# Transformer block: causal attention and ternary gated feed-forward over four batches

A Trainium2 kernel in raw Bass, and a series of changes to it. Each change is traced through the code, then its result is given.

`order` builds one list, `STEPS`, and the engines work through it, each doing its own part of a step: PE the products and transposes, ACT the copies to fp16 high halves, Exp and Tanh, DVE most low halves, reductions and residual sums, Pool the constants, powers and block sums, SP the DMAs. Attention runs in 16 slots (four batches by four groups of four heads); `q_stack` and `k_stack` rotate through three buffers holding 96 rows of split halves, with the row maximum and its constant in rows 96 and 97. General products share four PSUM banks in turn, guarded by `work_full` and `work_free`, while scores and probabilities have two banks each with their own counters. `maxima` reduces each slot's ten units in 16 pieces into `row_max`, and `probs_` subtracts that maximum inside its matmul. Counting semaphores carry every order between engines, and also between dependent instructions of one engine.

## The inputs

The reference program's inputs, by name, type and shape:

~~~text
L0_attn_x: float32 [4, 512, 512]
L0_attn_Wqkv: float32 [512, 1536]
L0_attn_Wo: float32 [512, 512]
L0_ffn_w1: float32 [1365, 512]
L0_ffn_w3: float32 [1365, 512]
L0_ffn_w2: float32 [512, 1365]
~~~

## The kernel

This version passes the check below. Parts that the changes do not touch are left out, as marked.

~~~python
from contextlib import ExitStack
import concourse.bass as bass
from concourse import mybir
F32 = mybir.dt.float32
F16 = mybir.dt.float16
ACT = mybir.ActivationFunctionType
ALU = mybir.AluOpType
AX_X = mybir.AxisListType.X
RMAX = bass.bass_isa.ReduceOp.max
RADD = bass.bass_isa.ReduceOp.add
P = 128
D = 512
S = 512
BATCHES = 4
HD = 32
HEADS = D // HD
HG = P // HD
GROUPS = HEADS // HG
SLOTS = BATCHES * GROUPS
KC = D // P
ST = S // P
HIDDEN = int(2 * D * 4 / 3)
HC = -(-HIDDEN // P)
HLAST = HIDDEN - (HC - 1) * P
EPS = 1e-5
NORM_SCALE = 16.0
WEIGHT_TOP = 64.0
QK_SHRINK = 1.0 / 128
V_SHRINK = 1.0 / 16
MAX_UNIT = 32768.0
MASK = -1e30
LOWEST = -3e38
ROUND = 1.5 * 2.0 ** 23
G_SHRINK = 1.0 / 4096
NW = 4
STACKS = 3
STACK_ROWS = {"q": ("hi", "lo", "hi"), "k": ("hi", "hi", "lo")}
UNITS = []
for pair in range(HG // 2):
    h = 2 * pair
    UNITS += [[(h, 3, 0, 512)], [(h, 2, 0, 384), (h, 0, 384, 128)],
              [(h, 1, 0, 256), (h + 1, 1, 256, 256)],
              [(h + 1, 3, 0, 512)], [(h + 1, 2, 0, 384), (h + 1, 0, 384, 128)]]
NU = len(UNITS)
PIECES = NU // 2
BEFORE = [sum(len(unit) for unit in UNITS[:u]) for u in range(NU + 1)]
NP = BEFORE[NU]
SELECTS = 6
ADDS = 6
WEIGHTS = ("w1", "w3", "w2")
LAG = 3
PARTS = 4
def part(m, j):
    if m == "w2":
        return j, j + 1, HIDDEN
    return 3 * j, min(HC, 3 * j + 3), D
def chunks_under(m, j):
    _, end, cols = part(m, j)
    return -(-end * cols // D)
def spread(anchors, fillers):
    total, laid, out = sum(w for w, _ in fillers), 0.0, []
    rest = list(fillers)
    for j, anchor in enumerate(anchors):
        out += anchor
        while rest and laid + rest[0][0] / 2 <= total * (j + 1) / len(anchors):
            w, steps = rest.pop(0)
            laid += w
            out += steps
    for _, steps in rest:
        out += steps
    return out
def preparation():
    out = [[("weight_sum", WEIGHTS[0], j)] for j in range(PARTS)] + [[], []]
    for m, after in zip(WEIGHTS, WEIGHTS[1:] + (None,)):
# ... lines 75 to 85 left out
        if after:
            out[-LAG].append(("weight_load", after, PARTS - 1))
            out[-2].append(("weight_sum", after, 2))
            out += [[("weight_sum", after, 3)], [], []]
    return [(1.0, steps) for steps in out]
def ffn_up(b):
    out = []
    for c in range(HC):
        out += [(1.7, [("gate", b, c)]), (1.7, [("lin", b, c)])]
    return out
def next_x(b):
    out = [(0.4, [("stats_x", b, i)]) for i in range(ST)]
    out += [(0.4, [("norm_x", b, i)]) for i in range(ST)]
    out += [(0.4, [("xt", b, i)]) for i in range(ST)]
    return out + [(0.0, [("x_load", b + 1)])]
def merged(a, b):
    at = [((n + 0.5) / len(part_), k, x) for k, part_ in enumerate((a, b)) for n, x in enumerate(part_)]
    return [x for _, _, x in sorted(at, key=lambda t: t[:2])]
def slot(s, early, late):
    front = [[("scores", s + 1, 0)], [("scores", s + 1, 1)]] if s + 1 < SLOTS else [[]]
    o = spread(front, early)
    if s:
        o += [("values", s - 1), ("sums", s - 1)]
    back = []
    for p in range(PIECES):
        back.append([("probs", s, p)])
        if s + 1 < SLOTS and p + 2 < PIECES:
            back.append([("scores", s + 1, p + 2)])
        if s + 1 < SLOTS and p == 3:
            back.append([("max_row", s + 1)])
    return o + spread(back, late)
def qk(s):
    return [(2.5, [("q", s)]), (2.5, [("k", s)])] if s < SLOTS else []
def order():
    o = [("stats_x", 0, i) for i in range(ST)] + [("norm_x", 0, i) for i in range(ST)]
    o += [("xt", 0, i) for i in range(ST)] + [("x_load", 1)]
    o += [("weight_scale",), ("split", 0), ("split", 1), ("q", 0), ("k", 0), ("split", 2), ("split", 3)]
# ... lines 123 to 131 left out
    for s in range(SLOTS):
# ... lines 133 to 136 left out
        elif g == 0:
            late += [(2.5, [("v", b, i)]) for i in range(2)]
            late += [(2.5, [("project", b - 1, i), ("stats_y", b - 1, i)]) for i in range(ST)]
            late += [(2.5, [("v", b, 2), ("norm_y", b - 1, 0)]), (0.4, [("yt", b - 1, 0), ("norm_y", b - 1, 1)]),
                     (2.5, [("v", b, 3)]), (0.4, [("yt", b - 1, 1), ("norm_y", b - 1, 2)]),
                     (0.4, [("yt", b - 1, 2), ("norm_y", b - 1, 3)]), (0.4, [("yt", b - 1, 3)])]
            ups = ffn_up(b - 1)
        elif g == 1:
            late += ups[:10]
        elif g == 2:
            late += ups[10:]
        else:
            downs = 2 if b == BATCHES - 1 else ST
            late += [(4.7, [("down", b - 1, i)] + ([("res_load", b, i - 1)] if i else [])) for i in range(downs)]
            late.append((0.0, [("res_load", b, downs - 1)]))
        if g == 1 and b + 1 < BATCHES:
            late = merged(late, next_x(b + 1))
        o += slot(s, early, late)
    b = BATCHES - 1
    o += [("down", b - 1, 2), ("values", SLOTS - 1), ("sums", SLOTS - 1), ("down", b - 1, 3),
          ("res_load", b, 2), ("res_load", b, 3)]
    for i in range(ST):
        o += [("project", b, i), ("stats_y", b, i)]
        if i:
            o.append(("norm_y", b, i - 1))
        if i > 1:
            o.append(("yt", b, i - 2))
    o += [("norm_y", b, ST - 1), ("yt", b, ST - 2), ("yt", b, ST - 1)]
    for _, steps in ffn_up(b):
        o += steps
    return o + [("down", b, i) for i in range(ST)]
STEPS = order()
def numbered(*kinds):
    return {step: n for n, step in enumerate(s for s in STEPS if s[0] in kinds)}
WORK = numbered("xt", "yt", "q", "k", "v", "max_row", "project", "gate", "lin", "down", "weight_turn", "sums", "values")
HALF = numbered("xt", "yt", "q", "k", "max_row")
SPLIT = numbered("split", "wo_split")
assert sorted(s for s in STEPS if s[0] == "xt") == [("xt", b, i) for b in range(BATCHES) for i in range(ST)]
def bank_of(step):
    return WORK[step] % NW
def turn_of(step):
    return WORK[step] // NW + 1
def split_columns(j):
    if j == 2 * GROUPS:
        return slice(2 * D, 3 * D)
    g, k = divmod(j, 2)
    return slice(k * D + g * P, k * D + (g + 1) * P)
def build(nc, x, wqkv, wo, w1, w3, w2, out):
# ... lines 185 to 189 left out
    with ExitStack() as ctx:
        def sb(name, shape, dt):
            return ctx.enter_context(nc.sbuf_tensor(name, shape, dt))
        def psum(name, shape, dt):
            return ctx.enter_context(nc.psum_tensor(name, shape, dt))
        def sem(name):
            return ctx.enter_context(nc.semaphore(name))
# ... lines 197 to 200 left out
        t_up = {m: sb(f"{m}_ternary", [P, KC, HIDDEN], F16) for m in ("w1", "w3")}
        t_down = sb("w2_ternary", [P, HC, D], F16)
        ident = sb("ident", [P, P], F32)
        ident16 = sb("ident16", [P, P], F16)
        mask = sb("mask", [P, S], F32)
        ones = sb("ones", [P, HD], F32)
        neg_half = sb("neg_half", [P, ST], F32)
        scalars = sb("scalars", [P, 64], F32)
        xn = sb("xn", [P, ST, D], F32)
        yn = sb("yn", [P, 2, D], F32)
        x_res = sb("x_res", [P, ST, D], F32)
        xt_hi = sb("xt_hi", [P, KC, S], F16)
        xt_lo = sb("xt_lo", [P, KC, S], F16)
        v_sb = sb("v_sb", [P, ST, D], F32)
        half = {(n, part_): sb(f"{n}_{part_}", [P, S], F16) for n in "qk" for part_ in ("hi", "lo")}
        q_stack = [sb(f"q_stack{i}", [P, HG, S], F16) for i in range(STACKS)]
        k_stack = [sb(f"k_stack{i}", [P, HG, S], F16) for i in range(STACKS)]
        spill = {key: nc.dram_tensor("_".join(key) + "_spill", [P, S], F16, kind="Internal").ap() for key in half}
        masked = sb("masked", [P, 2, S], F16)
        row_max = sb("row_max", [P, HG, ST], F32)
        max_hi = sb("max_hi", [HG * ST, P], F16)
        max_lo = sb("max_lo", [HG * ST, P], F16)
        probs = sb("probs", [P, NU, 512], F32)
        added = sb("added", [P, HG, S - P], F32)
        o_sb = sb("o_sb", [P, S], F32)
        ot_hi = sb("ot_hi", [P, GROUPS, S], F16)
        ot_lo = sb("ot_lo", [P, GROUPS, S], F16)
        stats = {n: sb(f"{n}_stats", [P, ST, 6], F32) for n in "xy"}
        mean_var = {n: sb(f"{n}_mean_var", [P, ST, 2], F32) for n in "xy"}
        var_eps = {n: sb(f"{n}_var_eps", [P, ST], F32) for n in "xy"}
        rstd = {n: sb(f"{n}_rstd", [P, ST], F32) for n in "xy"}
        RAW = HC * D
        late = sb("late", [P, 36864 // 4], F32)
        g_hi = late[:, 0:HC * S // 2].bitcast(F16).rearrange("p (c s) -> p c s", c=HC)
        g_lo = late[:, HC * S // 2:HC * S].bitcast(F16).rearrange("p (c s) -> p c s", c=HC)
        yt_hi = late[:, RAW:RAW + 1024].bitcast(F16).rearrange("p (c s) -> p c s", c=KC)
        yt_lo = late[:, RAW + 1024:RAW + 2048].bitcast(F16).rearrange("p (c s) -> p c s", c=KC)
# ... lines 238 to 246 left out
        def chunk_views(m, c):
            cols = P if c < HC - 1 else HLAST
            if m == "w2":
                return [t.rearrange("p (k n) -> p k n", k=ST)[:, :, c * P:c * P + cols]
                        for t in (raw[m], nat[:, 0:ST * HIDDEN])]
            return raw[m][:, c * D:(c + 1) * D], nat[:, c * D:(c + 1) * D]
        def raw_part(m, j):
            a, z, cols = part(m, j)
            return raw[m][:, a * cols:z * cols]
        def scalar(i, n=1):
            return scalars[:, i:i + n]
# ... lines 258 to 262 left out
        half_s = {"w1": 20, "w3": 21, "w2": 22}
        inv_s = {"w1": 23, "w3": 24, "w2": 25}
        neg_round = 26
        work = [psum(f"work{i}", [P, 512], F32) for i in range(NW)]
        score_bank = [psum(f"score_bank{i}", [P, 512], F32) for i in range(2)]
        prob_bank = [psum(f"prob_bank{i}", [P, 512], F32) for i in range(2)]
        x_loaded = [sem(f"x_loaded{i}") for i in range(ST)]
        res_loaded = [sem(f"res_loaded{i}") for i in range(ST)]
        wqkv_loaded = [sem(f"wqkv_loaded{i}") for i in range(KC)]
        wo_loaded = sem("wo_loaded")
        raw_loaded = [sem(f"raw_loaded{j}") for j in range(PARTS)]
        out_stored = [sem(f"out_stored{i}") for i in range(ST)]
        spilled = {key: sem("_".join(key) + "_spilled") for key in half}
        stacked = {n: [sem(f"{n}_stacked{i}") for i in range(STACKS)] for n in "qk"}
        max_placed = [sem(f"max_placed{i}") for i in range(STACKS)]
        stats_done = {n: sem(f"{n}_stats_done") for n in "xy"}
        aggr_done = {n: sem(f"{n}_aggr_done") for n in "xy"}
        var_done = {n: sem(f"{n}_var_done") for n in "xy"}
        rstd_done = {n: sem(f"{n}_rstd_done") for n in "xy"}
        norm_done = {n: sem(f"{n}_norm_done") for n in "xy"}
        work_full = [sem(f"work_full{i}") for i in range(NW)]
        work_free = [sem(f"work_free{i}") for i in range(NW)]
        half_done = sem("half_done")
        score_full = sem("score_full")
        score_free = sem("score_free")
        prob_full = sem("prob_full")
        prob_free = sem("prob_free")
# ... lines 290 to 314 left out
        def full(engine, step):
            engine.wait_ge(work_full[bank_of(step)], turn_of(step))
        def emptied(engine, step):
            engine.wait_ge(work_free[bank_of(step)], turn_of(step))
        block = ctx.enter_context(nc.Block())
        @block.sync
        def _(sp):
            for i in range(ST):
                sp.dma_start(xn[:, i, :], x_v[0, :, i, :]).then_inc(x_loaded[i], 16)
            for c in range(KC):
                sp.dma_start(wqkv_raw[:, c, :], wqkv_v[:, c, :]).then_inc(wqkv_loaded[c], 16)
            sp.dma_start(wo_raw, wo_v).then_inc(wo_loaded, 16)
            for i in range(ST):
                sp.dma_start(x_res[:, i, :], x_v[0, :, i, :]).then_inc(res_loaded[i], 16)
            def x_load(b):
                if b == BATCHES:
                    return
                for i in range(ST):
                    full(sp, ("xt", b - 1, i))
                    sp.dma_start(xn[:, i, :], x_v[b, :, i, :]).then_inc(x_loaded[i], 16)
            def place(step):
                n, s = step
                dst = (q_stack if n == "q" else k_stack)[s % STACKS]
                emptied(sp, step)
                for part_ in ("hi", "lo"):
                    sp.dma_start(spill[n, part_], half[n, part_][:]).then_inc(spilled[n, part_], 16)
                if s >= STACKS:
                    sp.wait_ge(prob_full, NU * (s - STACKS + 1))
                elif n == "k":
                    sp.wait_ge(unit_rows_set, s + 1)
                for part_ in ("hi", "lo"):
                    sp.wait_ge(spilled[n, part_], 16 * (s + 1))
                    for j in [j for j, at in enumerate(STACK_ROWS[n]) if at == part_]:
                        sp.dma_start(dst[j * HD:(j + 1) * HD, :, :],
                                     spill[n, part_].rearrange("(h d) s -> d h s", h=HG)).then_inc(stacked[n][s % STACKS], 16)
            def max_row(step):
                s = step[1]
                emptied(sp, step)
                for j, src in enumerate((max_hi, max_lo)):
                    dst = q_stack[s % STACKS][3 * HD + j:3 * HD + j + 1, :, :].rearrange("o h (t q) -> o (h t) q", q=P)
                    sp.dma_start(dst, src[:]).then_inc(max_placed[s % STACKS], 16)
            def down(step):
                _, b, i = step
                emptied(sp, step)
                sp.dma_start(out_v[b, :, i, :], x_res[:, i, :]).then_inc(out_stored[i], 16)
            def res_load(b, i):
                sp.wait_ge(out_stored[i], 16 * b)
                sp.dma_start(x_res[:, i, :], x_v[b, :, i, :]).then_inc(res_loaded[i], 16)
            def weight_load(m, j):
                n = WEIGHTS.index(m)
                a, z, _ = part(m, j)
                if n == 0:
                    sp.wait_ge(weights_split, 2 * GROUPS + 1)
                    if j == PARTS - 1:
                        sp.wait_ge(pad_zeroed, 1)
                else:
                    sp.wait_ge(ternary_done, HC * (n - 1) + chunks_under(m, j))
                if m == "w2":
                    sp.dma_start(raw_down[:, a:z, :],
# ... lines 374 to 378 left out
                if z == HC:
                    sp.dma_start(raw_rows[0:HLAST, HC - 1, :], w_dram[m][(HC - 1) * P:HIDDEN, :]).then_inc(raw_loaded[j], 16)
            for step in STEPS:
                if step[0] == "x_load":
# ... lines 383 to 393 left out
            for i in range(ST):
                sp.wait_ge(out_stored[i], 16 * BATCHES)
        @block.gpsimd
        def _(pool):
            pool.memset(ident[:], 0.0).then_inc(zeroed, 1)
            pool.memset(neg_half[:], -0.5).then_inc(zeroed, 1)
            pool.wait_ge(zeroed, 2)
            pool.affine_select(out=ident[:], in_=ident[:], compare_op=ALU.not_equal, fill=1.0, base=0,
                               pattern=[[-1, P]], channel_multiplier=1).then_inc(ident_made, 1)
            def power(n, b, i):
                pool.wait_ge(var_done[n], ST * b + i + 1)
                pool.tensor_tensor(rstd[n][:, i:i + 1], var_eps[n][:, i:i + 1], neg_half[:, 0:1],
                                   ALU.pow).then_inc(rstd_done[n], 1)
            def all_reduce(dst, src, op, n=1):
                pool.partition_all_reduce(scalar(dst, n), scalar(src, n), P, op).then_inc(reduced, 1)
            def constants():
                pool.memset(mask[:], 0.0).then_inc(zeroed, 1)
                pool.memset(ident16[:], 0.0).then_inc(zeroed, 1)
                pool.memset(ones[:], 1.0).then_inc(consts_done, 1)
                pool.wait_ge(zeroed, 4)
                pool.affine_select(out=mask[:, S - P:S], in_=mask[:, S - P:S], compare_op=ALU.is_ge, fill=MASK, base=0,
                                   pattern=[[-1, P]], channel_multiplier=1).then_inc(mask_made, 1)
                pool.affine_select(out=ident16[:], in_=ident16[:], compare_op=ALU.not_equal, fill=1.0, base=0,
                                   pattern=[[-1, P]], channel_multiplier=1).then_inc(consts_done, 1)
                for t in k_stack:
                    pool.memset(t[:], MAX_UNIT).then_inc(unit_rows_set, 1)
            def weight_scale():
                pool.wait_ge(wmax_done, 1)
                all_reduce(wmax_all, wmax_all, RMAX)
            def wo_scale_():
                pool.wait_ge(wmax_done, 2)
                all_reduce(womax_all, womax_all, RMAX)
            def select(s, pair):
                u = 5 * pair
                pool.wait_ge(prob_free, NU * s + u + 5)
                blocks = probs[:, u:u + 5, :].rearrange("p u (k c) -> p (u k) c", c=P)
                for first, step_, n in ((0, 4, 5), (7, 3, 2), (19, 1, 1)):
                    view = blocks[:, first:first + step_ * (n - 1) + 1:step_, :]
# ... lines 432 to 436 left out
                pool.tensor_tensor(sums, probs[:, u:u + 4:3, P:S], probs[:, u + 1:u + 5:3, 0:S - P],
                                   ALU.add).then_inc(added_done, 1)
                pool.wait_ge(added_done, n + 1)
                pool.tensor_tensor(sums[:, :, P:3 * P], sums[:, :, P:3 * P],
                                   probs[:, u + 2, :].rearrange("p (h c) -> p h c", h=2), ALU.add).then_inc(added_done, 1)
                pool.wait_ge(added_done, n + 2)
                pool.tensor_tensor(sums[:, :, 2 * P:3 * P], sums[:, :, 2 * P:3 * P],
                                   probs[:, u + 1:u + 5:3, S - P:S], ALU.add).then_inc(added_done, 1)
            def values(s):
                pool.wait_ge(o_hi_done, s + 1)
                pool.tensor_tensor(ot_lo[:, s % GROUPS, :], o_sb[:], ot_hi[:, s % GROUPS, :],
                                   ALU.subtract).then_inc(o_lo_done, 1)
            def lin(b, c):
                m = P if c < HC - 1 else HLAST
                pool.wait_ge(g_hi_done, HC * b + c + 1)
                pool.tensor_tensor(g_lo[0:m, c, :], g32[c % 2][0:m, :], g_hi[0:m, c, :],
                                   ALU.subtract).then_inc(g_lo_done, 1)
            def weight_sum(m):
                pool.wait_ge(abs_summed, PARTS * (WEIGHTS.index(m) + 1))
                all_reduce(abs_part_all[m], abs_part[m], RADD, PARTS)
            def weight_round(m, c):
                if c == 0:
                    pool.wait_ge(inv_made, WEIGHTS.index(m) + 1)
                rows = HLAST if m != "w2" and c == HC - 1 else P
                src = chunk_views(m, c)[0][0:rows]
                pool.tensor_scalar(src, src, scalars[0:rows, inv_s[m]:inv_s[m] + 1], ROUND, ALU.mult,
                                   ALU.add).then_inc(rounded, 1)
            for step in STEPS:
                if step[0] == "stats_x":
# ... lines 466 to 485 left out
        def _(act):
            def split(step):
                cols = split_columns(step[1])
                if SPLIT[step] == 0:
                    act.wait_ge(w_scaled, 1)
                act.activation(wqkv_hi[:, :, cols], wqkv_raw[:, :, cols], ACT.Copy,
                               scale=scalar(w_scale)).then_inc(weights_hi, 1)
            def wo_split():
                act.wait_ge(w_scaled, 2)
                act.activation(wo_hi[:], wo_raw, ACT.Copy, scale=scalar(wo_scale)).then_inc(weights_hi, 1)
            def turned_high(step, dst):
                i = step[2]
                full(act, step)
                act.activation(dst[:, :, i * P:(i + 1) * P],
                               work[bank_of(step)][:].rearrange("p (c s) -> p c s", c=KC),
                               ACT.Copy).then_inc(half_done, 1)
            def qk_high(step):
                n, s = step
                if s:
                    for part_ in ("hi", "lo"):
                        act.wait_ge(spilled[n, part_], 16 * s)
                full(act, step)
                act.activation(half[n, "hi"][:], work[bank_of(step)][:], ACT.Copy, scale=QK_SHRINK).then_inc(half_done, 1)
            def v(step):
                full(act, step)
                act.activation(v_sb[:, step[2], :], work[bank_of(step)][:], ACT.Copy,
                               scale=V_SHRINK).then_inc(work_free[bank_of(step)], 1)
            def max_row(step):
                s = step[1]
                if s:
                    act.wait_ge(max_placed[(s - 1) % STACKS], 32 * ((s - 1) // STACKS + 1))
                full(act, step)
                act.activation(max_hi[:], work[bank_of(step)][0:HG * ST, 0:P], ACT.Copy,
                               scale=-1.0 / MAX_UNIT).then_inc(half_done, 1)
            def exp(s, p):
                for u in (2 * p, 2 * p + 1):
                    act.wait_ge(prob_full, NU * s + u + 1)
                    act.activation(probs[:, u, :], prob_bank[u % 2][:], ACT.Exp,
                                   scale=scalar(exp_scale)).then_inc(prob_free, 1)
            def values(s):
                emptied(act, ("values", s))
                act.activation(ot_hi[:, s % GROUPS, :], o_sb[:], ACT.Copy).then_inc(o_hi_done, 1)
            def gate(step):
                _, b, c = step
                m = P if c < HC - 1 else HLAST
                full(act, step)
                if c:
                    emptied(act, ("lin", b, c - 1))
                act.activation(sig[0:m, :], work[bank_of(step)][0:m, :], ACT.Tanh,
                               scale=scalars[0:m, tanh_scale:tanh_scale + 1]).then_inc(tanh_done, 1)
            def lin(step):
                c = step[2]
                m = P if c < HC - 1 else HLAST
                emptied(act, step)
                act.activation(g_hi[0:m, c, :], g32[c % 2][0:m, :], ACT.Copy).then_inc(g_hi_done, 1)
            def weight_sum(m, j):
                n = WEIGHTS.index(m)
                loads = 2 * (n + 1) - (m == "w2") if j == PARTS - 1 else n + 1
                act.wait_ge(raw_loaded[j], 16 * loads)
                src = raw_part(m, j)
                if PARTS * n + j:
                    act.wait_ge(abs_summed, PARTS * n + j)
                act.activation(magnitudes[:, 0:src.shape[1]], src, ACT.Abs,
                               accum_out=scalar(abs_part[m] + j)).then_inc(abs_summed, 1)
            def weight_ternary(m, c):
                act.wait_ge(rounded, HC * WEIGHTS.index(m) + c + 1)
                if c == 0:
                    if m == WEIGHTS[0]:
                        act.wait_ge(weights_split, len(SPLIT))
                        act.wait_ge(neg_round_set, 1)
                    else:
                        full(act, ("weight_turn", WEIGHTS[WEIGHTS.index(m) - 1], HC - 1))
                src, dst = chunk_views(m, c)
                act.activation(dst, src, ACT.Sign, bias=scalar(neg_round)).then_inc(ternary_done, 1)
            for step in STEPS:
                if step[0] == "xt":
# ... lines 562 to 587 left out
        def _(dve):
            steps_done = [0]
            def scalar_step(ins):
                steps_done[0] += 1
                ins.then_inc(setup, 1)
                dve.wait_ge(setup, steps_done[0])
            def statistics(n, b, src, i):
                dve.bn_stats(stats[n][:, i, :], src[:, i, :]).then_inc(stats_done[n], 1)
                dve.wait_ge(stats_done[n], ST * b + i + 1)
                dve.bn_aggr(mean_var[n][:, i, :], stats[n][:, i, :]).then_inc(aggr_done[n], 1)
                dve.wait_ge(aggr_done[n], ST * b + i + 1)
                dve.tensor_scalar(var_eps[n][:, i:i + 1], mean_var[n][:, i, 1:2], EPS, NORM_SCALE ** -2,
                                  ALU.add, ALU.mult).then_inc(var_done[n], 1)
            def norm(n, b, src, dst, i):
                dve.wait_ge(rstd_done[n], ST * b + i + 1)
                dve.tensor_scalar(dst, src[:, i, :], mean_var[n][:, i, 0:1], rstd[n][:, i:i + 1],
                                  ALU.subtract, ALU.mult).then_inc(norm_done[n], 1)
            dve.memset(scalar(neg_round), -ROUND).then_inc(neg_round_set, 1)
            def part_max(c):
                dve.wait_ge(wqkv_loaded[c], 16)
                dve.tensor_reduce(scalar(wmax_part + c), wqkv_raw[:, c, :], AX_X, ALU.max,
                                  apply_absolute_value=True).then_inc(part_max_done, 1)
            def weight_scale():
                dve.wait_ge(part_max_done, KC)
                dve.tensor_reduce(scalar(wmax_all), scalar(wmax_part, KC), AX_X, ALU.max).then_inc(wmax_done, 1)
                dve.wait_ge(reduced, 1)
                scalar_step(dve.tensor_scalar(scalar(tmp), scalar(wmax_all), 1e-30, 1.0 / WEIGHT_TOP, ALU.max, ALU.mult))
                dve.reciprocal(scalar(w_scale), scalar(tmp)).then_inc(w_scaled, 1)
                shrink = NORM_SCALE * QK_SHRINK
                scalar_step(dve.tensor_scalar(scalar(exp_scale), scalar(tmp), scalar(tmp), HD ** -0.5 / shrink ** 2,
                                              ALU.mult, ALU.mult))
            def split(step):
                cols = split_columns(step[1])
                dve.wait_ge(weights_hi, SPLIT[step] + 1)
                dve.scalar_tensor_tensor(wqkv_lo[:, :, cols], wqkv_raw[:, :, cols], scalar(w_scale),
                                         wqkv_hi[:, :, cols], ALU.mult, ALU.subtract).then_inc(weights_split, 1)
            def wo_scale_():
                dve.wait_ge(wo_loaded, 16)
                dve.tensor_reduce(scalar(womax_all), wo_raw.rearrange("p c n -> p (c n)"), AX_X, ALU.max,
                                  apply_absolute_value=True).then_inc(wmax_done, 1)
                dve.wait_ge(reduced, 2)
                scalar_step(dve.tensor_scalar(scalar(womax_all), scalar(womax_all), 1e-30, 1.0 / WEIGHT_TOP, ALU.max, ALU.mult))
                dve.reciprocal(scalar(wo_scale), scalar(womax_all)).then_inc(w_scaled, 1)
                scalar_step(dve.tensor_scalar(scalar(project_scale), scalar(womax_all), scalar(tmp),
                                              1.0 / (NORM_SCALE * V_SHRINK), ALU.mult, ALU.mult))
            def wo_split(step):
                dve.wait_ge(weights_hi, SPLIT[step] + 1)
                dve.scalar_tensor_tensor(wo_lo[:], wo_raw, scalar(wo_scale), wo_hi[:],
                                         ALU.mult, ALU.subtract).then_inc(weights_split, 1)
            def turned_low(step, hi, lo):
                i, bank = step[2], bank_of(step)
                cols = slice(i * P, (i + 1) * P)
                dve.wait_ge(half_done, HALF[step] + 1)
                dve.tensor_tensor(lo[:, :, cols], work[bank][:].rearrange("p (c s) -> p c s", c=KC), hi[:, :, cols],
                                  ALU.subtract).then_inc(work_free[bank], 1)
            def qk_low(step):
                n, bank = step[0], bank_of(step)
                dve.wait_ge(half_done, HALF[step] + 1)
                dve.scalar_tensor_tensor(half[n, "lo"][:], work[bank][:], QK_SHRINK, half[n, "hi"][:],
                                         ALU.mult, ALU.subtract).then_inc(work_free[bank], 1)
            def max_row(step):
                bank = bank_of(step)
                dve.wait_ge(half_done, HALF[step] + 1)
                dve.scalar_tensor_tensor(max_lo[:], work[bank][0:HG * ST, 0:P], -1.0 / MAX_UNIT, max_hi[:],
                                         ALU.mult, ALU.subtract).then_inc(work_free[bank], 1)
            def maxima(s, p):
                if s == 0 and p == 0:
                    dve.wait_ge(mask_made, 1)
                for u in (2 * p, 2 * p + 1):
                    dve.wait_ge(score_full, NU * s + u + 1)
                    for j, (h, tile, off, n) in enumerate(UNITS[u]):
                        k = NP * s + BEFORE[u] + j
                        if k > 1:
                            dve.wait_ge(score_free, k - 1)
                        dve.tensor_tensor_reduce(masked[:, k % 2, 0:n], score_bank[u % 2][:, off:off + n],
                                                 mask[:, S - n:S], 1.0, LOWEST, ALU.add, ALU.max,
                                                 row_max[:, h, tile:tile + 1]).then_inc(score_free, 1)
            def sums(step):
                s, bank = step[1], bank_of(step)
                full(dve, step)
                if s:
                    dve.wait_ge(o_lo_done, s)
                dve.reciprocal(o_sb[:], work[bank][:]).then_inc(work_free[bank], 1)
                emptied(dve, step)
                before = ("values", s)
                bank = bank_of(before)
                full(dve, before)
                dve.tensor_tensor(o_sb[:], work[bank][:], o_sb[:], ALU.mult).then_inc(work_free[bank], 1)
            def project(step):
                _, b, i = step
                bank = bank_of(step)
                full(dve, step)
                dve.wait_ge(res_loaded[i], 16 * (b + 1))
                dve.scalar_tensor_tensor(x_res[:, i, :], work[bank][:], scalar(project_scale), x_res[:, i, :],
                                         ALU.mult, ALU.add).then_inc(work_free[bank], 1)
            def norm_y(b, i):
                if i > 1:
                    full(dve, ("yt", b, i - 2))
                elif b:
                    full(dve, ("yt", b - 1, i + 2))
                norm("y", b, x_res, yn[:, i % 2, :], i)
            def gate(step):
                _, b, c = step
                bank = bank_of(step)
                m = P if c < HC - 1 else HLAST
                dve.wait_ge(tanh_done, HC * b + c + 1)
                dve.scalar_tensor_tensor(sig[0:m, :], sig[0:m, :], 1.0, work[bank][0:m, :],
                                         ALU.add, ALU.mult).then_inc(work_free[bank], 1)
            def lin(step):
                _, b, c = step
                bank = bank_of(step)
                m = P if c < HC - 1 else HLAST
                full(dve, step)
                emptied(dve, ("gate", b, c))
                if HC * b + c >= 2:
                    dve.wait_ge(g_lo_done, HC * b + c - 1)
                dve.scalar_tensor_tensor(g32[c % 2][0:m, :], sig[0:m, :], G_SHRINK, work[bank][0:m, :],
                                         ALU.mult, ALU.mult).then_inc(work_free[bank], 1)
            def down(step):
                i, bank = step[2], bank_of(step)
                full(dve, step)
                dve.scalar_tensor_tensor(x_res[:, i, :], work[bank][:], scalar(down_scale), x_res[:, i, :],
                                         ALU.mult, ALU.add).then_inc(work_free[bank], 1)
            def weight_load(m, j):
                if m == "w1" and j == 0:
                    dve.wait_ge(weights_split, 2 * GROUPS + 1)
                    dve.memset(raw_rows[:, HC - 1, :], 0.0).then_inc(pad_zeroed, 1)
# ... lines 715 to 727 left out
            def weight_turn(step):
                _, m, c = step
                bank, cols = bank_of(step), P if c < HC - 1 else HLAST
                src = work[bank][:, 0:256].bitcast(F16).rearrange("p (k c) -> p k c", k=KC)
                full(dve, step)
                if m == "w2":
                    dst = t_down[0:cols, c, :].rearrange("p (k c) -> p k c", k=KC)
                    dve.tensor_copy(dst, src[0:cols, :, :]).then_inc(work_free[bank], 1)
                else:
                    dve.tensor_copy(t_up[m][:, :, c * P:c * P + cols], src[:, :, 0:cols]).then_inc(work_free[bank], 1)
# ... lines 738 to 785 left out
        def _(pe):
            pe.wait_ge(ident_made, 1)
            def open_work(step):
                bank = bank_of(step)
                if turn_of(step) > 1:
                    pe.wait_ge(work_free[bank], turn_of(step) - 1)
                return bank
            def products(bank, terms):
                for n, (lhs, rhs) in enumerate(terms):
                    last = pe.matmul(bank, lhs, rhs, start=(n == 0), stop=(n == len(terms) - 1))
                return last
            def split_terms(a_hi, a_lo, b_hi, b_lo):
                return [(a_hi, b_hi), (a_hi, b_lo), (a_lo, b_hi)]
            def turn(step, src, ready, n):
                bank = open_work(step)
                pe.wait_ge(ready, n)
                for c in range(KC):
                    last = pe.transpose(work[bank][:, c * P:(c + 1) * P], src[:, c * P:(c + 1) * P], ident[:])
                last.then_inc(work_full[bank], 1)
            def qk(step):
                n, s = step
# ... lines 807 to 818 left out
            def v(step):
                _, b, i = step
                bank = open_work(step)
                if b == 0 and i == 0:
                    pe.wait_ge(weights_split, SPLIT["split", 2 * GROUPS] + 1)
                rows = slice(i * P, (i + 1) * P)
                terms = []
                for c in range(KC):
                    terms += [(a[:, c, rows], w[:, c, 2 * D:3 * D])
                              for a, w in split_terms(xt_hi, xt_lo, wqkv_hi, wqkv_lo)]
                products(work[bank][:], terms).then_inc(work_full[bank], 1)
            def scores(s, p):
                if p == 0:
                    for n in "qk":
                        pe.wait_ge(stacked[n][s % STACKS], 16 * 3 * (s // STACKS + 1))
                q, k = q_stack[s % STACKS], k_stack[s % STACKS]
                for u in (2 * p, 2 * p + 1):
                    if NU * s + u >= 2:
                        pe.wait_ge(score_free, NP * s + BEFORE[u - 1] if u else NP * (s - 1) + BEFORE[NU - 1])
                    for h, tile, off, n in UNITS[u]:
                        last = pe.matmul(score_bank[u % 2][:, off:off + n], q[0:3 * HD, h, tile * P:(tile + 1) * P],
                                         k[0:3 * HD, h, 0:n], start=True, stop=True)
                    last.then_inc(score_full, 1)
            def max_row(step):
                bank = open_work(step)
                pe.wait_ge(score_free, NP * (step[1] + 1))
                pe.transpose(work[bank][0:HG * ST, 0:P], row_max[:].rearrange("p h t -> p (h t)"),
                             ident[:]).then_inc(work_full[bank], 1)
            def probs_(s, p):
                if p == 0:
                    if s < STACKS:
                        pe.wait_ge(unit_rows_set, s + 1)
                    pe.wait_ge(max_placed[s % STACKS], 32 * (s // STACKS + 1))
                q, k = q_stack[s % STACKS], k_stack[s % STACKS]
                rows = 3 * HD + 2
                for u in (2 * p, 2 * p + 1):
                    if NU * s + u >= 2:
                        pe.wait_ge(prob_free, NU * s + u - 1)
                    for h, tile, off, n in UNITS[u]:
                        kt = ST - 1 - tile
                        last = pe.matmul(prob_bank[u % 2][:, off:off + n], k[0:rows, h, kt * P:(kt + 1) * P],
                                         q[0:rows, h, S - n:S], start=True, stop=True)
                    last.then_inc(prob_full, 1)
            def values(step):
                s = step[1]
# ... lines 864 to 869 left out
                for kt in range(ST):
                    for h in range(HG):
# ... lines 872 to 874 left out
                        last = pe.matmul(work[bank][HD * h:HD * (h + 1), S - n:S], v_sb[:, kt, col:col + HD],
                                         probs[:, u, off:off + n], start=(kt == 0), stop=(kt == ST - 1),
                                         skip_group_check=True)
                last.then_inc(work_full[bank], 1)
            def sums(step):
                s = step[1]
                bank = open_work(step)
                if s == 0:
                    pe.wait_ge(consts_done, 2)
                pe.wait_ge(added_done, ADDS * (s + 1))
                for cols in (slice(0, P), slice(P, S)):
                    for h in range(HG):
                        src = probs[:, 5 * (h // 2) + 3 * (h % 2), cols] if cols.start == 0 else added[:, h, :]
                        last = pe.matmul(work[bank][HD * h:HD * (h + 1), cols], ones[:], src,
                                         start=True, stop=True, skip_group_check=True)
                last.then_inc(work_full[bank], 1)
            def project(step):
                _, b, i = step
                bank = open_work(step)
                if i == 0:
                    pe.wait_ge(o_lo_done, GROUPS * (b + 1))
                    if b == 0:
                        pe.wait_ge(weights_split, len(SPLIT))
                rows = slice(i * P, (i + 1) * P)
                terms = []
# ... lines 900 to 914 left out
            def down(step):
                _, b, i = step
                bank = open_work(step)
                for c in range(HC):
# ... lines 919 to 921 left out
                    for g in (g_hi, g_lo):
                        last = pe.matmul(work[bank][:], g[0:m, c, i * P:(i + 1) * P], t_down[0:m, c, :],
                                         start=(c == 0 and g is g_hi), stop=(c == HC - 1 and g is g_lo))
                last.then_inc(work_full[bank], 1)
            def weight_turn(step):
                _, m, c = step
# ... lines 928 to 933 left out
                for k in range(KC):
# ... lines 935 to 937 left out
                    else:
                        src = nat[:, c * D + k * P:c * D + (k + 1) * P]
                        last = pe.transpose(dst[:, k * P:(k + 1) * P], src, ident16[:])
                last.then_inc(work_full[bank], 1)
            for step in STEPS:
                if step[0] == "xt":
# ... lines 944 to 968 left out
_INS = ["L0_attn_x", "L0_attn_Wqkv", "L0_attn_Wo", "L0_ffn_w1", "L0_ffn_w3", "L0_ffn_w2"]
def kernel(**inputs):
# ... lines 971 to 975 left out
    for name in _INS:
        a = np.ascontiguousarray(inputs[name])
        arrays[f"in_{name}"] = a
        args.append(nc.dram_tensor(f"in_{name}", a.shape, mybir.dt.from_np(a.dtype), kind="ExternalInput").ap())
    out = nc.dram_tensor("out_y", (BATCHES, S, D), F32, kind="ExternalOutput").ap()
# ... lines 981 to 984 left out
~~~

## The check

Each version is built for the chip and then run in the instruction-level simulator with its race detector on. The run must end, and the outputs must be finite and agree with the reference within bounds. A version can fail by a data race (a PSUM bank conflict among them), a semaphore race, a deadlock, NaN or inf, wrong values, a read of memory that it has not written, or a refusal by the build. The simulator fills memory that was never written with NaN and refuses most reads of bytes that still belong to an earlier tile.

## Change 1, to the kernel above

~~~diff
--- before.py
+++ after.py
@@ -34,7 +34,6 @@
 G_SHRINK = 1.0 / 4096
 NW = 4
 STACKS = 3
-STACK_ROWS = {"q": ("hi", "lo", "hi"), "k": ("hi", "hi", "lo")}
 UNITS = []
 for pair in range(HG // 2):
     h = 2 * pair
@@ -95,12 +94,10 @@
     return out
 def next_x(b):
     out = [(0.4, [("stats_x", b, i)]) for i in range(ST)]
-    out += [(0.4, [("norm_x", b, i)]) for i in range(ST)]
-    out += [(0.4, [("xt", b, i)]) for i in range(ST)]
+    out += [(0.4, [("norm_x", b, 0)])]
+    for i in range(ST):
+        out.append((0.4, [("xt", b, i)] + ([("norm_x", b, i + 1)] if i + 1 < ST else [])))
     return out + [(0.0, [("x_load", b + 1)])]
-def merged(a, b):
-    at = [((n + 0.5) / len(part_), k, x) for k, part_ in enumerate((a, b)) for n, x in enumerate(part_)]
-    return [x for _, _, x in sorted(at, key=lambda t: t[:2])]
 def slot(s, early, late):
     front = [[("scores", s + 1, 0)], [("scores", s + 1, 1)]] if s + 1 < SLOTS else [[]]
     o = spread(front, early)
@@ -150,7 +147,7 @@
             late += [(4.7, [("down", b - 1, i)] + ([("res_load", b, i - 1)] if i else [])) for i in range(downs)]
             late.append((0.0, [("res_load", b, downs - 1)]))
         if g == 1 and b + 1 < BATCHES:
-            late = merged(late, next_x(b + 1))
+            late += next_x(b + 1)
         o += slot(s, early, late)
     b = BATCHES - 1
     o += [("down", b - 1, 2), ("values", SLOTS - 1), ("sums", SLOTS - 1), ("down", b - 1, 3),
@@ -215,7 +212,6 @@
         half = {(n, part_): sb(f"{n}_{part_}", [P, S], F16) for n in "qk" for part_ in ("hi", "lo")}
         q_stack = [sb(f"q_stack{i}", [P, HG, S], F16) for i in range(STACKS)]
         k_stack = [sb(f"k_stack{i}", [P, HG, S], F16) for i in range(STACKS)]
-        spill = {key: nc.dram_tensor("_".join(key) + "_spill", [P, S], F16, kind="Internal").ap() for key in half}
         masked = sb("masked", [P, 2, S], F16)
         row_max = sb("row_max", [P, HG, ST], F32)
         max_hi = sb("max_hi", [HG * ST, P], F16)
@@ -336,17 +332,14 @@
                 n, s = step
                 dst = (q_stack if n == "q" else k_stack)[s % STACKS]
                 emptied(sp, step)
-                for part_ in ("hi", "lo"):
-                    sp.dma_start(spill[n, part_], half[n, part_][:]).then_inc(spilled[n, part_], 16)
                 if s >= STACKS:
                     sp.wait_ge(prob_full, NU * (s - STACKS + 1))
                 elif n == "k":
                     sp.wait_ge(unit_rows_set, s + 1)
-                for part_ in ("hi", "lo"):
-                    sp.wait_ge(spilled[n, part_], 16 * (s + 1))
-                    for j in [j for j, at in enumerate(STACK_ROWS[n]) if at == part_]:
-                        sp.dma_start(dst[j * HD:(j + 1) * HD, :, :],
-                                     spill[n, part_].rearrange("(h d) s -> d h s", h=HG)).then_inc(stacked[n][s % STACKS], 16)
+                for j, part_ in enumerate(("hi", "lo", "hi") if n == "q" else ("hi", "hi", "lo")):
+                    for h in range(HG):
+                        sp.dma_start(dst[j * HD:(j + 1) * HD, h, :],
+                                     half[n, part_][h * HD:(h + 1) * HD, :]).then_inc(stacked[n][s % STACKS], 16)
             def max_row(step):
                 s = step[1]
                 emptied(sp, step)
@@ -502,8 +495,7 @@
             def qk_high(step):
                 n, s = step
                 if s:
-                    for part_ in ("hi", "lo"):
-                        act.wait_ge(spilled[n, part_], 16 * s)
+                    act.wait_ge(stacked[n][(s - 1) % STACKS], 16 * 3 * HG * ((s - 1) // STACKS + 1))
                 full(act, step)
                 act.activation(half[n, "hi"][:], work[bank_of(step)][:], ACT.Copy, scale=QK_SHRINK).then_inc(half_done, 1)
             def v(step):
@@ -830,7 +822,7 @@
             def scores(s, p):
                 if p == 0:
                     for n in "qk":
-                        pe.wait_ge(stacked[n][s % STACKS], 16 * 3 * (s // STACKS + 1))
+                        pe.wait_ge(stacked[n][s % STACKS], 16 * 3 * HG * (s // STACKS + 1))
                 q, k = q_stack[s % STACKS], k_stack[s % STACKS]
                 for u in (2 * p, 2 * p + 1):
                     if NU * s + u >= 2:
~~~

The change copies `half` straight into `q_stack` and `k_stack` with `3 * HG` DMAs per placement instead of through `spill`, and appends `next_x` with interleaved `norm_x` and `xt` steps. Two things are to be checked: whether the `stacked` thresholds in `scores` and `qk_high` cover every DMA that reads `half`, and whether every engine can progress through the new order of steps in `late`.

`place` issues `3 * HG` = 12 DMAs for each of q and k, each adding 16 to `stacked[n][s % STACKS]`, so one placement adds 192. `scores` waits for `16 * 3 * HG * (s // STACKS + 1)`: 192 in slots 0 to 2, 384 in slots 3 to 5, the full count each time. Slot s + 3 cannot add early, because its `place` first waits for `prob_full` at `NU * (s + 1)`. `qk_high` waits for the full count of slot s - 1 before ACT rewrites `half[n, "hi"]`, and `qk_low` follows through `half_done`. Both parts of `half` have been read by then.

In the new `next_x` all `stats_x` steps come first, and `norm_x` i stands ahead of `xt` i. `norm` waits for `rstd_done`, which `power` supplies from the statistics. `xt` i needs a bank freed by the step four numbers earlier in `WORK`, and `numbered` recounts from `STEPS`. `turned_low` frees its own bank without needing `norm_x` i + 1, and `x_load` comes last. Each of these waits points to an earlier step, so no circle forms.

Verdict: it passes the check.

Result: the version passed the check.

## Change 2, on top of change 1

~~~diff
--- before.py
+++ after.py
@@ -94,10 +94,12 @@
     return out
 def next_x(b):
     out = [(0.4, [("stats_x", b, i)]) for i in range(ST)]
-    out += [(0.4, [("norm_x", b, 0)])]
-    for i in range(ST):
-        out.append((0.4, [("xt", b, i)] + ([("norm_x", b, i + 1)] if i + 1 < ST else [])))
+    out += [(0.4, [("norm_x", b, i)]) for i in range(ST)]
+    out += [(0.4, [("xt", b, i)]) for i in range(ST)]
     return out + [(0.0, [("x_load", b + 1)])]
+def merged(a, b):
+    at = [((n + 0.5) / len(part_), k, x) for k, part_ in enumerate((a, b)) for n, x in enumerate(part_)]
+    return [x for _, _, x in sorted(at, key=lambda t: t[:2])]
 def slot(s, early, late):
     front = [[("scores", s + 1, 0)], [("scores", s + 1, 1)]] if s + 1 < SLOTS else [[]]
     o = spread(front, early)
@@ -268,7 +270,6 @@
         wo_loaded = sem("wo_loaded")
         raw_loaded = [sem(f"raw_loaded{j}") for j in range(PARTS)]
         out_stored = [sem(f"out_stored{i}") for i in range(ST)]
-        spilled = {key: sem("_".join(key) + "_spilled") for key in half}
         stacked = {n: [sem(f"{n}_stacked{i}") for i in range(STACKS)] for n in "qk"}
         max_placed = [sem(f"max_placed{i}") for i in range(STACKS)]
         stats_done = {n: sem(f"{n}_stats_done") for n in "xy"}
~~~

The change restores the earlier body of `next_x` and the definition of `merged`, leaves the call `late += next_x(b + 1)`, and removes the semaphores `spilled`. Two things are to be checked: whether nothing in the kernel still refers to `spilled`, and whether placing all `norm_x` steps before the `xt` steps keeps every wait on `norm_done` and `work_free` satisfiable.

`spilled` was named in `place`, by a `then_inc` and a wait, and in `qk_high`, by a wait. In the version it starts from, `place` increments `stacked` and `qk_high` waits for `stacked[n][(s - 1) % STACKS]`, so of the printed lines only the definition still named it. The returning `merged` is a plain function; the call stays `late += next_x(b + 1)`, so it moves no step.

`next_x` now gives four `stats_x`, four `norm_x`, four `xt` and one `x_load`. `norm` waits for `rstd_done` at `ST * b + i + 1`; Pool's `power` raises it after `var_done`, which `statistics` raises in the earlier steps. `norm_x` is not among the kinds of `WORK`, so it holds no bank, and `norm_done` still rises in the order of i.

Each `xt` waits in `open_work` for the step four numbers before it, which stands earlier in `STEPS`, and its own bank is freed by `turned_low` after `turned_high`. No `norm_x` remains between them. `order` opens batch 0 in this same sequence, and every wait stays satisfiable.

Verdict: it passes the check.

Result: the version passed the check.

## Change 3, to the kernel above

~~~diff
--- before.py
+++ after.py
@@ -410,13 +410,13 @@
                 pool.memset(mask[:], 0.0).then_inc(zeroed, 1)
                 pool.memset(ident16[:], 0.0).then_inc(zeroed, 1)
                 pool.memset(ones[:], 1.0).then_inc(consts_done, 1)
-                pool.wait_ge(zeroed, 4)
+                pool.wait_ge(zeroed, 3)
                 pool.affine_select(out=mask[:, S - P:S], in_=mask[:, S - P:S], compare_op=ALU.is_ge, fill=MASK, base=0,
                                    pattern=[[-1, P]], channel_multiplier=1).then_inc(mask_made, 1)
                 pool.affine_select(out=ident16[:], in_=ident16[:], compare_op=ALU.not_equal, fill=1.0, base=0,
                                    pattern=[[-1, P]], channel_multiplier=1).then_inc(consts_done, 1)
                 for t in k_stack:
-                    pool.memset(t[:], MAX_UNIT).then_inc(unit_rows_set, 1)
+                    pool.memset(t[3 * HD:P, :, :], MAX_UNIT).then_inc(unit_rows_set, 1)
             def weight_scale():
                 pool.wait_ge(wmax_done, 1)
                 all_reduce(wmax_all, wmax_all, RMAX)
~~~

The change lowers the wait on `zeroed` in `constants` from 4 to 3 and limits the `k_stack` memsets to partitions `3 * HD` to `P`. Two things are to be checked: whether the wait on `zeroed` orders both `affine_select` instructions after the memsets of `mask` and `ident16`, and whether every `k_stack` row that `scores` and `probs_` read has been written.

`zeroed` gains one from each of four memsets, in the order `ident`, `neg_half`, `mask`, `ident16`; `ones` counts on `consts_done`. `pool.wait_ge(zeroed, 2)` has already accounted for the first two. With `pool.wait_ge(zeroed, 3)` the memset of `mask` is enough to let Pool go on, so the select on `mask` is ordered. The memset of `ident16` would bring the fourth increment, and nothing waits for it. Completion of a Pool instruction gates whoever waits on its semaphore; it does not hold back the next one. The second `affine_select` therefore reads `ident16` unordered with the memset that zeroes it: a data race.

The rows of `k_stack` are all written: the DMAs of `place` fill 0 to 95 and the memset 96 to 127, while `scores` reads 96 rows and `probs_` 98. The narrow memset still carries a second fault. Each core serves its 16 partitions counted from the instruction's first one, so these 32 go to Q7 cores 0 and 1, while cores 6 and 7 may still write them for the `ident16` select. It is issued after that select, so the race on `ident16` is met first.

Verdict: it fails with a data race.

Result: the version failed with a data race.

~~~text
RaceCondition: Single-core race (core 0)
READ(ident16) without proper synchronization with prior op WRITE(ident16) which is Pool instruction #14, but this READ is only synchronized with Pool instructions through #13.
Prior Instruction I-526 :  PL Memset out=[dt.float16@ident16_set:[[128, 128], [1, 128]]] mode=Const constant=0  update:S[zeroed]++1
Current Instruction I-532 :  PL TensorScalarAffineSelect out=[dt.float16@ident16_set:[[128, 128], [1, 128]]] in=[R[Pool_val_1065353216_533], dt.float16@ident16_set:[[128, 128], [1, 128]]] base=0 pattern=[[-1, 128]] channel_multiplier=1 compare_op=AluOpType.not_equal fill_value=nan  update:S[consts_done]++1
~~~

## Change 4, to the kernel above

~~~diff
--- before.py
+++ after.py
@@ -834,14 +834,14 @@
                 q, k = q_stack[s % STACKS], k_stack[s % STACKS]
                 for u in (2 * p, 2 * p + 1):
                     if NU * s + u >= 2:
-                        pe.wait_ge(score_free, NP * s + BEFORE[u - 1] if u else NP * (s - 1) + BEFORE[NU - 1])
+                        pe.wait_ge(score_free, NU * s + u - 1)
                     for h, tile, off, n in UNITS[u]:
                         last = pe.matmul(score_bank[u % 2][:, off:off + n], q[0:3 * HD, h, tile * P:(tile + 1) * P],
                                          k[0:3 * HD, h, 0:n], start=True, stop=True)
                     last.then_inc(score_full, 1)
             def max_row(step):
                 bank = open_work(step)
-                pe.wait_ge(score_free, NP * (step[1] + 1))
+                pe.wait_ge(score_free, NU * (step[1] + 1))
                 pe.transpose(work[bank][0:HG * ST, 0:P], row_max[:].rearrange("p h t -> p (h t)"),
                              ident[:]).then_inc(work_full[bank], 1)
             def probs_(s, p):
~~~

The change makes the waits on `score_free` in `scores` and `max_row` count by `NU` instead of `NP` and `BEFORE`, with `maxima` as it was. Two things are to be checked: whether the threshold in `scores` implies that `maxima` has finished reading the `score_bank` about to be overwritten, and whether the threshold in `max_row` implies that all of `row_max` is written.

`maxima` adds one to `score_free` per entry of a unit, and the ten units hold 1, 2, 2, 1, 2, 1, 2, 2, 1 and 2 entries, 16 in all. `scores` now waits for `NU * s + u - 1`. In slot 0, unit 2 waits for 1; unit 0 has one entry, so `score_bank[0]` has been read. Unit 3 waits for 2 and writes all 512 columns of `score_bank[1]`, which unit 1 filled.

The two reductions of unit 1 raise the count to 2 and to 3. The first reads columns 0 to 383, the second, `(h, 0, 384, 128)`, columns 384 to 511 of the same bank. At count 2 the second may still be reading while PE starts writing. Nothing orders the two engines on that PSUM bank, and the hardware does not arbitrate: a bank conflict.

`max_row` waits for 10 in slot 0, where `row_max` takes 16 reductions, so six may be missing. That second fault is met later: the tenth reduction belongs to unit 6, whose matmuls PE issues after those of unit 3.

Verdict: it fails with a data race.

Result: the version failed with a data race.

~~~text
PsumBankConflict: PSUM bank conflict (core 0): PE WRITE(score_bank1) and the earlier DVE READ(score_bank1) both use PSUM bank 5, partitions 0-31, and nothing orders them: the earlier instruction is DVE instruction #43 and engine PE is only synchronized with DVE instructions through #42. Two engines may not access one 2048-byte PSUM bank within the same 32-partition quadrant at the same time, reads included and whether or not their bytes overlap (here partitions 0-127 on DVE and 0-127 on PE): the bank is one single-ported RAM per partition and the hardware does not arbitrate. On trn2 the NEFF runs to completion and NRT reports TRAINIUM_NC_ERROR_TYPE_PSUM_COLLISION (NRT_EXEC_COMPLETED_WITH_ERR, code 1004), a colliding read can return corrupted data and a colliding Activation or DVE write is mostly dropped; measured for every pairing of a PE write, an Activation read or write and a DVE read or write in one block, clean across quadrants and across banks. Order the two with a semaphore wait, or put them on different banks. (neuron-cc's scheduler fences such pairs, in a pass concourse does not run; Tile serializes the accesses to each PSUM bank.)
[cut]
~~~

## Change 5, on top of change 1

~~~diff
--- before.py
+++ after.py
@@ -42,8 +42,6 @@
               [(h + 1, 3, 0, 512)], [(h + 1, 2, 0, 384), (h + 1, 0, 384, 128)]]
 NU = len(UNITS)
 PIECES = NU // 2
-BEFORE = [sum(len(unit) for unit in UNITS[:u]) for u in range(NU + 1)]
-NP = BEFORE[NU]
 SELECTS = 6
 ADDS = 6
 WEIGHTS = ("w1", "w3", "w2")
@@ -212,7 +210,7 @@
         half = {(n, part_): sb(f"{n}_{part_}", [P, S], F16) for n in "qk" for part_ in ("hi", "lo")}
         q_stack = [sb(f"q_stack{i}", [P, HG, S], F16) for i in range(STACKS)]
         k_stack = [sb(f"k_stack{i}", [P, HG, S], F16) for i in range(STACKS)]
-        masked = sb("masked", [P, 2, S], F16)
+        masked = sb("masked", [P, S], F16)
         row_max = sb("row_max", [P, HG, ST], F32)
         max_hi = sb("max_hi", [HG * ST, P], F16)
         max_lo = sb("max_lo", [HG * ST, P], F16)
@@ -268,7 +266,6 @@
         wo_loaded = sem("wo_loaded")
         raw_loaded = [sem(f"raw_loaded{j}") for j in range(PARTS)]
         out_stored = [sem(f"out_stored{i}") for i in range(ST)]
-        spilled = {key: sem("_".join(key) + "_spilled") for key in half}
         stacked = {n: [sem(f"{n}_stacked{i}") for i in range(STACKS)] for n in "qk"}
         max_placed = [sem(f"max_placed{i}") for i in range(STACKS)]
         stats_done = {n: sem(f"{n}_stats_done") for n in "xy"}
@@ -647,13 +644,11 @@
                     dve.wait_ge(mask_made, 1)
                 for u in (2 * p, 2 * p + 1):
                     dve.wait_ge(score_full, NU * s + u + 1)
-                    for j, (h, tile, off, n) in enumerate(UNITS[u]):
-                        k = NP * s + BEFORE[u] + j
-                        if k > 1:
-                            dve.wait_ge(score_free, k - 1)
-                        dve.tensor_tensor_reduce(masked[:, k % 2, 0:n], score_bank[u % 2][:, off:off + n],
-                                                 mask[:, S - n:S], 1.0, LOWEST, ALU.add, ALU.max,
-                                                 row_max[:, h, tile:tile + 1]).then_inc(score_free, 1)
+                    for h, tile, off, n in UNITS[u]:
+                        last = dve.tensor_tensor_reduce(masked[:, 0:n], score_bank[u % 2][:, off:off + n],
+                                                        mask[:, S - n:S], 1.0, LOWEST, ALU.add, ALU.max,
+                                                        row_max[:, h, tile:tile + 1])
+                    last.then_inc(score_free, 1)
             def sums(step):
                 s, bank = step[1], bank_of(step)
                 full(dve, step)
@@ -826,14 +821,14 @@
                 q, k = q_stack[s % STACKS], k_stack[s % STACKS]
                 for u in (2 * p, 2 * p + 1):
                     if NU * s + u >= 2:
-                        pe.wait_ge(score_free, NP * s + BEFORE[u - 1] if u else NP * (s - 1) + BEFORE[NU - 1])
+                        pe.wait_ge(score_free, NU * s + u - 1)
                     for h, tile, off, n in UNITS[u]:
                         last = pe.matmul(score_bank[u % 2][:, off:off + n], q[0:3 * HD, h, tile * P:(tile + 1) * P],
                                          k[0:3 * HD, h, 0:n], start=True, stop=True)
                     last.then_inc(score_full, 1)
             def max_row(step):
                 bank = open_work(step)
-                pe.wait_ge(score_free, NP * (step[1] + 1))
+                pe.wait_ge(score_free, NU * (step[1] + 1))
                 pe.transpose(work[bank][0:HG * ST, 0:P], row_max[:].rearrange("p h t -> p (h t)"),
                              ident[:]).then_inc(work_full[bank], 1)
             def probs_(s, p):
~~~

The change gives `masked` a single buffer, makes `maxima` increment `score_free` once per unit without waits between its reductions, counts by `NU`, and removes `spilled`. Two things are to be checked: whether one `score_free` increment per unit covers all its reads of `score_bank` and writes of `row_max`, and whether successive writes to `masked` are ordered.

`last.then_inc(score_free, 1)` sits on the final reduction of each unit, and VectorE works its queue as a strict FIFO, so one increment stands for the whole unit. `scores` waits for `NU * s + u - 1`, the number of units up to u - 2, the previous user of `score_bank[u % 2]`. `max_row` waits for `NU * (step[1] + 1)`, all ten units. The counts fit the increments here.

Every reduction now writes `masked[:, 0:n]` from column 0. In slot 0, unit 0 writes columns 0 to 511 after `score_full` reaches 1, and the first reduction of unit 1 writes columns 0 to 383 after it reaches 2. PE gives that second increment without waiting for unit 0's reduction, since `scores` waits for `score_free` only from `NU * s + u >= 2`. No wait for unit 0's completion lies between the two writes. The Trainium skill's page "VectorE: DVE Perf Modes" calls the flush after an op a start-to-start gap, not a data-visibility fence. The two writes of `masked` race. `maxima` takes its result from `row_max`, so the check's ordering rule breaks here, not a value that `maxima` uses.

Verdict: it fails with a data race.

Result: the version failed with a data race.

~~~text
RaceCondition: Single-core race (core 0)
WRITE(masked) without proper synchronization with prior op WRITE(masked) which is DVE instruction #39, but this WRITE is only synchronized with DVE instructions through #35.
Prior Instruction I-2243 : DVE TENSOR_TENSOR_REDUCE_ADD_MAX wait:S[score_full]>=1 out=[dt.float16@masked_set:[[512, 128], [1, 512]], dt.float32@row_max_set+3:[[16, 128], [1, 1]]] in=[dt.float32@score_bank0_set:[[512, 128], [1, 512]], dt.float32@mask_set:[[512, 128], [1, 512]], -300000000000000000000000000000000000000, 1] isa_opcode=174 verify=True op_name=TENSOR_TENSOR_REDUCE_ADD_MAX rd1_en=True subdim=0 shape=CustomDveShape.TTSS imm2=0.0 row=1 perf_max=0 stateful=False 
[cut]
~~~

## Change 6, on top of change 1

~~~diff
--- before.py
+++ after.py
@@ -268,7 +268,6 @@
         wo_loaded = sem("wo_loaded")
         raw_loaded = [sem(f"raw_loaded{j}") for j in range(PARTS)]
         out_stored = [sem(f"out_stored{i}") for i in range(ST)]
-        spilled = {key: sem("_".join(key) + "_spilled") for key in half}
         stacked = {n: [sem(f"{n}_stacked{i}") for i in range(STACKS)] for n in "qk"}
         max_placed = [sem(f"max_placed{i}") for i in range(STACKS)]
         stats_done = {n: sem(f"{n}_stats_done") for n in "xy"}
@@ -822,7 +821,7 @@
             def scores(s, p):
                 if p == 0:
                     for n in "qk":
-                        pe.wait_ge(stacked[n][s % STACKS], 16 * 3 * HG * (s // STACKS + 1))
+                        pe.wait_ge(stacked[n][s % STACKS], 16 * 3 * (s // STACKS + 1))
                 q, k = q_stack[s % STACKS], k_stack[s % STACKS]
                 for u in (2 * p, 2 * p + 1):
                     if NU * s + u >= 2:
~~~

The change removes the semaphores `spilled` and lowers the `stacked` threshold in `scores` by the factor `HG`. Two things are to be checked: whether no code still refers to `spilled`, and whether the `stacked` value for which `scores` waits implies that all the DMAs issued by `place` into that `q_stack` and `k_stack` have landed.

In the version it starts from, `place` increments only `stacked`, and `qk_high` waits for `stacked[n][(s - 1) % STACKS]`. Those two functions held the printed uses of `spilled`, so its definition can go.

For q of slot 0, `place` issues 12 DMAs, j from 0 to 2 and h from 0 to 3, with no wait between them. Each adds 16 to `stacked["q"][0]`, 192 in total. `scores` at `p == 0` now waits for `16 * 3 * (s // STACKS + 1)`, which is 48. The Trainium skill's page "DMA: Bandwidth & Descriptors" states that DMAs of one issuing engine need not complete in order and that an intermediate semaphore value does not tell which bytes have landed. The first three DMAs can bring the 48, and so can later ones, so the wait names no definite set: a semaphore race.

The matmul of unit 0 reads `q[0:3 * HD, h, tile * P:(tile + 1) * P]` for head 0, the destinations of the first, fifth and ninth DMA. Even the first three landing would cover only rows 0 to 31 of it. PE can pass the wait with nine or more transfers outstanding.

Verdict: it fails with a semaphore race.

Result: the version failed with a semaphore race.

~~~text
SemaphoreRace: PE (I-3931) waits for semaphore $121 q_stacked0 >= 48, which can be met by SP (I-74) (incremented it to 16), SP (I-75) (incremented it to 32), SP (I-76) (incremented it to 48) and also by SP (I-81) (incremented it to 128), SP (I-82) (incremented it to 144), SP (I-83) (incremented it to 160): on hardware the wait may pass after either.
~~~
